# A change to a kernel

A Trainium2 kernel in raw Bass. Each change is traced through the code before it is run; then its result is given, and at the end why.

## The inputs

From the reference program:

~~~python
kernel_name = 'mk_prb_d1_jaxref_r8_94a32c'
~~~

The reference program's inputs, by name, type and shape:

~~~text
L0_attn_x: float32 [4, 1024, 128]
L0_attn_Wq: float32 [128, 128]
L0_attn_Wk: float32 [128, 64]
L0_attn_Wv: float32 [128, 64]
L0_attn_memory: float32 [64, 64]
L0_attn_memory_norm: float32 [64]
L0_attn_memory_weight: float32 [1]
L0_ffn_gw1: float32 [32, 128]
L0_ffn_gb1: float32 [32]
L0_ffn_gw2: float32 [8, 32]
L0_ffn_gb2: float32 [8]
L0_ffn_qWm: float32 [128, 128]
L0_ffn_qU: float32 [8, 128, 16]
L0_ffn_qS: float32 [8, 16]
L0_ffn_qV: float32 [8, 16, 128]
L0_ffn_qb: float32 [128]
L0_ffn_kWm: float32 [128, 128]
L0_ffn_kU: float32 [8, 128, 16]
L0_ffn_kS: float32 [8, 16]
L0_ffn_kV: float32 [8, 16, 128]
L0_ffn_kb: float32 [128]
L0_ffn_vWm: float32 [128, 128]
L0_ffn_vU: float32 [8, 128, 16]
L0_ffn_vS: float32 [8, 16]
L0_ffn_vV: float32 [8, 16, 128]
L0_ffn_vb: float32 [128]
L0_ffn_oWm: float32 [128, 128]
L0_ffn_oU: float32 [8, 128, 16]
L0_ffn_oS: float32 [8, 16]
L0_ffn_oV: float32 [8, 16, 128]
L0_ffn_ob: float32 [128]
~~~

## The kernel

This version passes the check below. Parts that the changes do not touch are left out, as marked.

~~~python
import concourse.bass as bass
from concourse import mybir
from contextlib import ExitStack
FP32 = mybir.dt.float32
BF16 = mybir.dt.bfloat16
ALU = mybir.AluOpType
ACT = mybir.ActivationFunctionType
AX = mybir.AxisListType
def attention_mix_kernel(nc, x, w_attn, w_main, u_t, v_er, s_er, b_qkv, b_o, g_w1, g_b1, g_w2, g_b2,
                         mem_aug, mem_w, ident_in, before_in, out):
    B, S, D = x.shape
    E = g_w2.shape[1]
    GH = g_w1.shape[1]
    HD = 8
    NH = D // HD
    T = S // 128
    J = 4
    HG = NH // J
    RG = 2 * HG
    RU = 2 * RG
    NG = B * RG
    NU = 2 * NG
    HQ = S // 2
    ST = HQ // 128
    GC = J * HD
    MW = D // 2 + 1
    SCALE = float(HD) ** -0.5
    EPS = 1e-5
    PARTS = 3
    TWO_ONES = 1.0 + 0x3F80 / 2 ** 23
    KR = 6 * HD
    KX = KR + 2
    Q_RUNS = [(0, 3, 0), (3, 2, 0), (5, 1, 0)]
    K_RUNS = [(0, 3, 0), (3, 2, 1), (5, 1, 2)]
    LOADS = 2 * (len(Q_RUNS) + len(K_RUNS))
    SHIFTS = 8
    JOB = 16 * PARTS
    q_parts = nc.dram_tensor("q_parts", (NG, J, PARTS, HD, S), BF16, kind="Internal").ap()
    k_parts = nc.dram_tensor("k_parts", (NG, J, PARTS, HD, S), BF16, kind="Internal").ap()
    ctx = ExitStack()
    with ctx:
        def sb(name, shape, dt=FP32):
            return ctx.enter_context(nc.sbuf_tensor(name, shape, dt))
        def sem(name):
            return ctx.enter_context(nc.semaphore(name))
# ... lines 46 to 59 left out
        ident = sb("ident", [128, 128])
        before = sb("before", [1, E, E])
# ... lines 62 to 89 left out
        a_mem = elu_e[:, :].rearrange("p (t a c) -> p t a c", t=T, a=2)
        mem_inv = sb("mem_inv", [128, 2, ST, 2])
        v_all = sb("v_all", [128, 2 * RG, T, J, HD])
        v_now = sb("v_now", [128, 2, T, J, 48])
        exp_q = sb("exp_q", [128, 2, 2, S], BF16)
        exp_k = sb("exp_k", [128, 2, 2, S], BF16)
        max_q = sb("max_q", [128, 2, J, S], BF16)
        max_k = sb("max_k", [128, 2, J, HQ], BF16)
        neg_max = sb("neg_max", [128, 2, 16])
        max_parts = sb("max_parts", [128, 2, 2, 16], BF16)
        ident_b = sb("ident_b", [128, 128], BF16)
        shift = sb("shift", [32, 2, 128], BF16)
        heads_sb = sb("heads_sb", [128, ST, J, 2, HD + 1])
        p_exp = sb("p_exp", [128, 2, J, HQ])
        pv_sb = sb("pv_sb", [128, HQ])
        sum_inv = sb("sum_inv", [128, ST, J, 2])
        ctx_all = sb("ctx_all", [128, 2 * RU, ST, GC])
        ctx_b = elu_t[:, :].rearrange("p (t d) -> p t d", t=T)
        ctx_t = sb("ctx_t", [128, S])
        mixed = sb("mixed", [128, T, D])
        psum = ctx.enter_context(nc.psum_tensor("psum", [128, 8 * 512], FP32))
        def bank(n, k=1):
            return psum[:, n * 512:(n + k) * 512]
        def slot(n):
            return bank(3 + 2 * (n % 2), 2)
        pv_bank = bank(7)
        x_first = sem("x_first")
        x_rest = sem("x_rest")
        w_first = sem("w_first")
        w_loaded = sem("w_loaded")
        init_step = sem("init_step")
        init_done = sem("init_done")
        exp_init = sem("exp_init")
# ... lines 123 to 127 left out
        xn_ready = sem("xn_ready")
# ... lines 129 to 161 left out
        exp_loaded = sem("exp_loaded")
        shift_loaded = sem("shift_loaded")
        v_staged = sem("v_staged")
        scores_ready = sem("scores_ready")
        exp_done = sem("exp_done")
        pv_done = sem("pv_done")
        pv_evac = sem("pv_evac")
        ring_full = sem("ring_full")
        ring_free = sem("ring_free")
        maxima_turned = sem("maxima_turned")
        maxima_taken = sem("maxima_taken")
        heads_turned = sem("heads_turned")
        heads_taken = sem("heads_taken")
        heads_copied = sem("heads_copied")
        top_done = sem("top_done")
        maxima_split = sem("maxima_split")
        inv_done = sem("inv_done")
        ctx_gathered = sem("ctx_gathered")
        ct_ready = sem("ct_ready")
        ct_evac = sem("ct_evac")
# ... lines 182 to 187 left out
        ACT_TAKES = 14
        GATE_STEPS = 12
        TAKE = {"x": 1, "q": 3, "k": 5, "v": 7}
        def take(name, part):
            return TAKE[name] + part % 2 + 6 * (part // 2)
        LEAD = T + T // 2 + 1
        FIRST, LAST = -LEAD, NU * T
        END = LAST + 1
        N_MAX = 2 * LAST
        K_HEADS, K_TURN, K_ACT, K_DVE = 3, 4, 7, 2
        def has_max(s):
            return 0 <= s + LEAD < LAST
        def has_scores(s):
            return 0 <= s < LAST
        def has_pv(s):
            return 0 <= s - 1 < LAST
        def turns_heads(u):
            return u % 2 == 0 and 0 <= u // 2 - 1 < NG
        def turns_maxima(u):
            return 0 <= u + 1 < NU
        A_ROW = {0: ("x", 0), 1: ("turn", 0), 2: ("turn", 1), 3: ("x", 1), 4: ("q", 0), 5: ("q", 1), 6: ("k", 0),
                 7: ("k", 1), 8: ("v", 0), 9: ("v", 1), 10: ("q", 2), 11: ("q", 3), 12: ("k", 2), 13: ("k", 3),
                 14: ("v", 2), 15: ("v", 3)}
        D_ROW = {3: ("out", 0), 4: ("hidden", 0), 5: ("logits", 0), 7: ("gates", 0), 8: ("weights", 0),
                 10: ("memory", 0), 11: ("memory", 1)}
        OF_OUTPUT = ("turn", "out", "share", "gather", "mix", "store")
        def row_of(name, b):
            r = b - 1 if name in OF_OUTPUT else b + 1
            return r if 0 <= r < B else None
        def placed(table, u):
            if 0 <= u < NU and u % RU in table:
                name, part = table[u % RU]
                r = row_of(name, u // RU)
                if r is not None:
                    return name, part, r
            return None
        score_ring, slot_ring = [], []
        for s in range(FIRST, LAST):
            u, kt = s // T, s % T
            if has_max(s):
                slot_ring += [("max", 2 * (s + LEAD)), ("max", 2 * (s + LEAD) + 1)]
            if kt == K_DVE and placed(D_ROW, u):
                slot_ring.append(("task", u))
            for j in range(J if has_scores(s) else 0):
                score_ring.append(("score", J * s + j))
                if j == 1 and kt == K_HEADS and turns_heads(u):
                    score_ring.append(("heads", u))
                if j == 1 and kt == K_TURN and turns_maxima(u):
                    score_ring.append(("turn", u))
                if j == 1 and kt == K_ACT and placed(A_ROW, u):
                    score_ring.append(("task", u))
        score_place = {entry: i for i, entry in enumerate(score_ring)}
        slot_place = {entry: i for i, entry in enumerate(slot_ring)}
        def score_bank(name, n):
            return bank(score_place[name, n] % 3)
        def max_slot(name, n):
            return slot(slot_place[name, n])
        VECTOR = {(0, 0): [[("norm", 0)], []], (0, 2): [[("norm", 1)], []], (2, 0): [[("norm", 2)], []],
# ... lines 246 to 252 left out
        SCALAR = {(6, 0): [("gate exp", 0)], (6, 1): [("neg", 0)], (6, 2): [("neg", 1)], (6, 3): [("tanh", 0)],
                  (6, 4): [("tanh", 1)], (6, 6): [("exp", 0)], (6, 7): [("exp", 1)]}
        POOL = {(0, 7): [("gather", 0)], (1, 7): [("mix", 0)], (4, 0): [("store", 0)], (5, 7): [("split", 0)],
                (7, 7): [("split", 1)], (12, 0): [("memory", 0)], (12, 3): [("split", 2)], (13, 7): [("split", 3)]}
        T_FIRST = {-13: [("hidden", 0, bank(7))], -12: [("logits", 0, bank(7))], -10: [("memory", 0, bank(0, 2))],
# ... lines 258 to 260 left out
        V_FIRST = {-13: [[("hidden", 0)], []], -12: [[("logits", 0)], [("gate", 2)]],
# ... lines 262 to 265 left out
        def load_rows(eng, dst, at0, parts, runs, done):
            for block, count, part in runs:
                at = at0 + HD * block
                eng.dma_start(dst[at:at + HD * count, :, :],
                              parts[HD * part:HD * (part + count)]).then_inc(done, 16)
        def load_exp(eng, dst, slot_no, parts, group, runs):
            for h in range(2):
                rows = parts[group].rearrange("(p h) c d s -> h (c d) p s", h=2)[h]
                load_rows(eng, dst[:, slot_no, :, :], 64 * h, rows, runs, exp_loaded)
        def load_max(eng, group):
            done = max_loaded[group % 2]
            q_rows = q_parts[group].rearrange("j c d s -> (c d) j s")
            k_rows = k_parts[group].rearrange("j c d s -> (c d) j s")
            for c in range(2):
                load_rows(eng, max_q[:, group % 2, :, :], 64 * c, q_rows, Q_RUNS, done)
                load_rows(eng, max_k[:, group % 2, :, :], 64 * c, k_rows[:, :, c * HQ:(c + 1) * HQ], K_RUNS, done)
        def store_part(eng, k, b, c, done):
            part = (part_hi[:, k, :], part_mid[:, k % 2, :], part_lo[:, k % 2, :])[c]
            dst, at = ((q_parts, c), (k_parts, PARTS - 1 - c))[k % 2]
            first = b * RG + (k // 2) * HG
            eng.dma_start(dst[first:first + HG, :, at, :, :].rearrange("g j d s -> (g j) d s"),
                          part).then_inc(done, 16)
        def load_q_half(eng, half, done):
            cols = slice(half * HQ, (half + 1) * HQ)
            rows = q_parts[0].rearrange("j c d s -> (c d) j s")
            for c in range(2):
                load_rows(eng, max_q[:, 0, :, cols], 64 * c, rows[:, :, cols], Q_RUNS, done)
        def load_first_k(eng, run, done):
            rows = k_parts[0].rearrange("j c d s -> (c d) j s")
            for c in range(2):
                load_rows(eng, max_k[:, 0, :, :], 64 * c, rows[:, :, c * HQ:(c + 1) * HQ], [run], done)
        WEIGHTS = [(w_m[:, :, :], w_main), (u_sb[:, :, :], u_t), (v_sb[:, :, :], v_er), (s_sb[:, :], s_er),
# ... lines 298 to 302 left out
        def _(sp):
            for b in range(B):
                sp.dma_start(x_all[:, b * T:(b + 1) * T, :],
                             x[b].rearrange("(t p) d -> p t d", p=128)).then_inc(x_rest if b else x_first, 16)
            for k in range(2):
                sp.wait_ge(hi_ready, 2 * k + 2)
                store_part(sp, k, 0, 0, first_stored[k][0])
                sp.wait_ge(first_step, 4 * k + 4)
                store_part(sp, k, 0, 1, first_stored[k][1])
                sp.wait_ge(first_split, 2 * k + 2)
                store_part(sp, k, 0, 2, first_stored[k][2])
            for c in range(PARTS):
                sp.wait_ge(first_stored[1][c], 16)
                load_first_k(sp, K_RUNS[PARTS - 1 - c], first_k_loaded)
            for c in range(PARTS):
                sp.wait_ge(first_stored[0][c], 16)
            load_q_half(sp, 1, second_q_loaded)
            sp.wait_ge(exp_init, 2)
            load_exp(sp, exp_q, 0, q_parts, 0, Q_RUNS)
            load_exp(sp, exp_k, 0, k_parts, 0, K_RUNS)
            load_max(sp, 1)
            def place_shift(unit):
                sp.wait_ge(maxima_taken, unit + 1)
                half, g = unit % 2, unit // 2
                for c in range(2):
                    for h in range(2):
                        row = 64 * h + KR + c
                        for p in range(2):
                            first = 16 * c + (2 * h + p) * ST
                            sp.dma_start(exp_q[row:row + 1, g % 2, p, half * HQ:(half + 1) * HQ],
                                         shift[first:first + ST, half, :]).then_inc(shift_loaded, 16)
            place_shift(0)
            for g in range(NG):
                if g + 1 < NG:
                    sp.wait_ge(scores_ready, J * 2 * T * g + 1)
                    load_exp(sp, exp_q, (g + 1) % 2, q_parts, g + 1, Q_RUNS)
                    load_exp(sp, exp_k, (g + 1) % 2, k_parts, g + 1, K_RUNS)
                place_shift(2 * g + 1)
                if g + 2 < NG:
                    sp.wait_ge(ring_full, 4 * T * (g + 1) + 1)
                    if (g + 2) % HG == 0:
                        sp.wait_ge(q_stored, JOB * ((g + 2) // HG))
                        sp.wait_ge(k_stored, JOB * ((g + 2) // HG))
                    load_max(sp, g + 2)
                if g + 1 < NG:
                    place_shift(2 * g + 2)
            for h in range(2):
                sp.wait_ge(out_summed, B + h)
                sp.dma_start(out[B - 1, h * HQ:(h + 1) * HQ].rearrange("(t p) d -> p t d", p=128),
                             mixed[:, h * ST:(h + 1) * ST, :]).then_inc(last_stored, 16)
            sp.wait_ge(last_stored, 32)
            sp.wait_ge(out_stored, 16 * (B - 1))
        @block.gpsimd
        def _(pool):
            pool.memset(half_power[:, :], -0.5).then_inc(init_step, 1)
            pool.wait_ge(init_step, 1)
            def first_root(part, k):
                pool.wait_ge(pow_in, k + 1)
                pool.tensor_tensor(rstd[:, 0, part], rstd[:, 1, part], half_power[:, part],
                                   ALU.pow).then_inc(pow_out, 1)
            first_root(slice(0, T), 0)
            pool.memset(gate_h[:, :], 0.0).then_inc(init_done, 1)
            pool.wait_ge(xn_ready, 2)
            for h in range(2):
                pool.memset(exp_k[64 * h + 32:64 * h + 64, :, :, :].bitcast(FP32), TWO_ONES).then_inc(exp_init, 1)
                pool.wait_ge(exp_init, 1 + h)
            pool.memset(v_now[:, :, :, :, :], 0.0).then_inc(init_step, 1)
            pool.wait_ge(init_step, 2)
            pool.wait_ge(w_first, 32)
            pool.tensor_copy(ident_b[:, :], ident[:, :])
            pool.memset(v_now[:, :, :, :, 2 * HD + HD:2 * HD + HD + 1], 1.0).then_inc(init_done, 1)
            pool.wait_ge(init_done, 2)
            def stage_v(g):
                b, branch = g // RG, g % RG // HG
                if g >= 2:
                    pool.wait_ge(pv_done, 2 * T * (g - 1))
                pool.wait_ge(act_took, b * ACT_TAKES + take("v", 2 * branch + 1))
                pool.tensor_copy(v_now[:, g % 2, :, :, 2 * HD:2 * HD + HD], v_all[:, g % (2 * RG), :, :, :]).then_inc(v_staged, 1)
            def split(k, b):
# ... lines 382 to 385 left out
                if b == 0:
                    for c in range(PARTS):
                        pool.wait_ge(first_stored[k % 2][c], 16)
                else:
                    pool.wait_ge(q_or_k, b * (2 * JOB) + (k // 2 - 1) * JOB)
                pool.tensor_copy(part_hi[:, k, :], full[:, k, :]).then_inc(split_step, 1)
                pool.wait_ge(split_step, n + 1)
                pool.tensor_tensor(rest[:, :], full[:, k, :], part_hi[:, k, :], ALU.subtract)
                pool.tensor_tensor(part_mid[:, k % 2, :], full[:, k, :], part_hi[:, k, :],
                                   ALU.subtract).then_inc(split_step, 1)
                pool.wait_ge(split_step, n + 2)
                pool.tensor_tensor(part_lo[:, k % 2, :], rest[:, :], part_mid[:, k % 2, :],
                                   ALU.subtract).then_inc(split_step, 1)
                pool.wait_ge(split_step, n + 3)
                for c in range(PARTS):
                    store_part(pool, k, b, c, q_or_k)
            def add_memory(b):
                am = a_mem.rearrange("p t a c -> p t (a c)")
                pool.wait_ge(memory_taken, 2 * b + 2)
                pool.wait_ge(w_loaded, 16 * len(WEIGHTS))
                pool.tensor_tensor(am, am, ob_row[:, :].unsqueeze(1).to_broadcast([128, T, D]),
                                   ALU.add).then_inc(x_step, 1)
                here = x_all[:, b * T:(b + 1) * T, :]
                pool.wait_ge(x_step, b * 2 + 1)
                pool.tensor_tensor(here, here, am, ALU.add).then_inc(x_step, 1)
            def gather(o, groups):
                for hg in groups:
                    pool.wait_ge(heads_taken, o * RG + HG + hg + 1)
                    pool.wait_ge(elu_ready, min(o + 2, B))
                    done = pool.tensor_copy(
                        ctx_b[:, :, hg * GC:(hg + 1) * GC].rearrange("p (h t) c -> p h t c", h=2),
                        ctx_all[:, (o % 2) * RU + RU // 2 + 2 * hg:(o % 2) * RU + RU // 2 + 2 * hg + 2, :, :])
                    if hg == groups[-1]:
                        done.then_inc(ctx_gathered, 1)
            def mix(o):
                pool.wait_ge(mix_ready, o + 1)
                pool.wait_ge(x_step, o * 2 + 2)
                pool.tensor_tensor(mixed[:, :, :], mixed[:, :, :], x_all[:, o * T:(o + 1) * T, :],
                                   ALU.add).then_inc(x_mixed, 1)
            def store_out(o):
                pool.wait_ge(out_summed, o + 1)
                pool.dma_start(out[o].rearrange("(t p) d -> p t d", p=128), mixed[:, :, :]).then_inc(out_stored, 16)
            def split_maxima(unit):
                pool.wait_ge(ring_free, 16 * (unit + 1))
                if unit >= 2:
                    pool.wait_ge(maxima_turned, unit - 1)
                top = max_parts[:, unit % 2, 0, :]
                pool.tensor_copy(top, neg_max[:, unit % 2, :]).then_inc(top_done, 1)
                pool.wait_ge(top_done, unit + 1)
                pool.tensor_tensor(max_parts[:, unit % 2, 1, :], neg_max[:, unit % 2, :], top,
                                   ALU.subtract).then_inc(maxima_split, 1)
            def divide_heads(group):
                pool.wait_ge(inv_done, group + 1)
                for h in range(2):
                    last = pool.tensor_tensor(
                        ctx_all[:, (2 * group + h) % (2 * RU), :, :].rearrange("p t (j d) -> p t j d", j=J),
                        heads_sb[:, :, :, h, 0:HD],
                        sum_inv[:, :, :, h].unsqueeze(3).to_broadcast([128, ST, J, HD]), ALU.mult)
                last.then_inc(heads_taken, 1)
            for c in range(PARTS):
# ... lines 446 to 453 left out
            for s in range(LAST):
                u, kt = s // T, s % T
                b, v = u // RU, u % RU
                if kt == 3 and turns_maxima(u):
# ... lines 458 to 480 left out
        def _(act):
            act.dma_start(ident[:, :], ident_in).then_inc(w_first, 16)
            act.dma_start(w_a[:, :, :], w_attn).then_inc(w_first, 16)
            for dst, src in WEIGHTS:
                act.dma_start(dst, src).then_inc(w_loaded, 16)
            act.wait_ge(w_loaded, 16 * len(WEIGHTS))
            nc.scalar.activation(mw[:, 1:2], mw[:, 0:1], ACT.Exp, scale=-1.0).then_inc(gate_exp, 1)
            def empty(name, part, b, src):
                n = take(name, part)
                half = slice((part % 2) * HQ, (part % 2 + 1) * HQ)
                branch = part // 2
                if n == 3 and b > 0:
                    act.wait_ge(q_stored, b * (2 * JOB) - JOB)
                    act.wait_ge(k_stored, b * (2 * JOB) - JOB)
                    act.wait_ge(elu_ready, b)
                act.wait_ge(to_act, b * ACT_TAKES + n)
                if name == "x":
                    nc.scalar.activation(xnt[:, half], src, ACT.Identity,
                                         accum_out=pooled[:, part:part + 1]).then_inc(act_took, 1)
                elif name == "v":
                    tiles = slice((part % 2) * ST, (part % 2 + 1) * ST)
                    first = (b % 2) * RG + branch * HG
                    heads = v_all[:, first:first + HG, tiles, :, :].rearrange("p g t j d -> p t g (j d)")
                    nc.scalar.activation(heads, src.rearrange("p (t g c) -> p t g c", t=ST, g=HG),
                                         ACT.Identity).then_inc(act_took, 1)
                else:
                    k = 2 * branch + (name == "k")
                    off = bias[:, k % 2:k % 2 + 1] if branch else 0.0
                    nc.scalar.activation(full[:, k, half], src, ACT.Identity, bias=off).then_inc(act_took, 1)
            def round_hi(name, part):
                k = int(name == "k")
                half = slice(part * HQ, (part + 1) * HQ)
                act.wait_ge(act_took, take(name, part))
                nc.scalar.activation(part_hi[:, k, half], full[:, k, half], ACT.Identity).then_inc(hi_ready, 1)
            def prepare(name, part, b):
                half = slice(part * HQ, (part + 1) * HQ)
                if name == "gate exp":
                    act.wait_ge(gate_step, b * GATE_STEPS + 2)
                    nc.scalar.activation(gate_e[:, :], logits[:, :], ACT.Exp,
                                         bias=gate_s[:, 0:1]).then_inc(gate_exp, 1)
                elif name == "neg":
                    act.wait_ge(act_took, b * ACT_TAKES + take("q", 1))
                    nc.scalar.activation(elu_a[:, half], full[:, 0, half], ACT.Relu, scale=-1.0).then_inc(neg_ready, 1)
                elif name == "tanh":
                    act.wait_ge(neg_ready, b * 2 + (part + 1))
                    nc.scalar.activation(elu_t[:, half], elu_a[:, half], ACT.Tanh, scale=-0.5)
                elif name == "exp":
                    if b > 0:
                        act.wait_ge(x_step, b * 2)
                    nc.scalar.activation(elu_e[:, half], elu_a[:, half], ACT.Exp, scale=-1.0).then_inc(tanh_ready, 1)
            def empty_turned(h, o, src):
                act.wait_ge(ct_ready, o * 2 + (h + 1))
                nc.scalar.activation(ctx_t[:, h * HQ:(h + 1) * HQ], src, ACT.Identity,
                                     bias=bias[:, 2:3]).then_inc(ct_evac, 1)
            def take_turned(u, src):
                act.wait_ge(maxima_turned, u + 2)
                if u >= 1:
                    act.wait_ge(shift_loaded, 16 * SHIFTS * u)
                nc.scalar.activation(shift[:, (u + 1) % 2, :], src[0:32, 0:128],
                                     ACT.Identity).then_inc(maxima_taken, 1)
            def take_heads(group, src):
                if group >= 1:
                    act.wait_ge(heads_taken, group)
                act.wait_ge(heads_turned, group + 1)
                nc.scalar.activation(heads_sb[:, :, :, :, :].rearrange("p t j h c -> p (t j h) c"),
                                     src.rearrange("p (n c) -> p n c", c=16)[:, :, 0:HD + 1],
                                     ACT.Identity).then_inc(heads_copied, 1)
            def evacuate(group):
                if group >= 1:
                    act.wait_ge(heads_turned, group)
                act.wait_ge(pv_done, 2 * T * (group + 1))
                nc.scalar.activation(pv_sb[:, :], pv_bank, ACT.Identity).then_inc(pv_evac, 1)
            for n, name in enumerate(("x", "q", "k")):
                for h in range(2):
                    empty(name, h, 0, bank(2 + 2 * n + h))
                    if n:
                        round_hi(name, h)
            for name in ("neg", "tanh", "exp"):
                for h in range(2):
                    prepare(name, h, 0)
            for h in range(2):
                empty("v", h, 0, bank(h))
            for s in range(FIRST, 0):
                if s == -11:
                    prepare("gate exp", 0, 0)
                for name, part, src in T_FIRST.get(s, ()):
                    if name in TAKE:
                        empty(name, part, 0, src)
                if s == K_TURN - T:
                    take_turned(-1, bank(0))
            for s in range(LAST):
                u, kt = s // T, s % T
                for j in range(J):
                    if j == 0 and s >= 2:
                        act.wait_ge(pv_done, s - 1)
                    act.wait_ge(scores_ready, J * s + j + 1)
                    nc.scalar.activation(p_exp[:, s % 2, j, :], score_bank("score", J * s + j), ACT.Exp,
                                         scale=SCALE).then_inc(exp_done, 1)
                    if j == 0 and kt == 1 and u >= 2 and u % 2 == 0:
                        evacuate(u // 2 - 1)
                    if j == 1 and kt == K_HEADS and turns_heads(u):
                        take_heads(u // 2 - 1, score_bank("heads", u))
                    if j == 1 and kt == K_TURN and turns_maxima(u):
                        take_turned(u, score_bank("turn", u))
                    if j == 1 and kt == K_ACT and placed(A_ROW, u):
                        name, part, r = placed(A_ROW, u)
                        if name == "turn":
                            empty_turned(part, r, score_bank("task", u))
                        else:
                            empty(name, part, r, score_bank("task", u))
                for name, part in SCALAR.get((u % RU, kt), ()):
                    if u // RU + 1 < B:
                        prepare(name, part, u // RU + 1)
            evacuate(NG - 1)
            take_heads(NG - 1, bank(2))
            o, hg = B - 1, HG - 1
            act.wait_ge(heads_taken, NG)
            act.wait_ge(ctx_gathered, B)
            first = (o % 2) * RU + RU // 2 + 2 * hg
            nc.scalar.activation(ctx_b[:, :, hg * GC:(hg + 1) * GC].rearrange("p (h t) c -> p h t c", h=2),
                                 ctx_all[:, first:first + 2, :, :], ACT.Identity).then_inc(ctx_gathered, 1)
            for h in range(2):
                empty_turned(h, o, bank(h))
        @block.tensor
        def _(pe):
            def taken(name, part, b):
                if name in TAKE:
                    pe.wait_ge(act_took, b * ACT_TAKES + take(name, part))
                elif name == "turn":
                    pe.wait_ge(ct_evac, b * 2 + part + 1)
                elif name == "hidden":
                    pe.wait_ge(hidden_ready, b + 1)
                elif name == "logits":
                    pe.wait_ge(gate_step, b * GATE_STEPS + 1)
                elif name == "gates":
                    pe.wait_ge(scale_taken, b + 1)
                elif name == "memory":
                    pe.wait_ge(memory_taken, b * 2 + part + 1)
                elif name == "weights":
                    pe.wait_ge(weights_ready, b + 1)
                elif name == "out":
                    pe.wait_ge(out_summed, b + 1)
            def prepare(name, part, b, dst):
                h, branch = part % 2, part // 2
                if name == "x":
                    pe.wait_ge(xn_ready, b * 2 + (h + 1))
                    for t in range(ST):
                        last = nc.tensor.transpose(dst[:, t * 128:(t + 1) * 128], xn[:, h * ST + t, :], ident[:, :])
                    last.then_inc(to_act, 1)
                elif name in ("q", "k"):
                    if branch:
                        pe.wait_ge(weights_ready, b + 1)
                    pe.wait_ge(act_took, b * ACT_TAKES + take("x", h))
                    w = (w_now if branch else w_a)[:, int(name == "k"), :]
                    nc.tensor.matmul(dst, w, xnt[:, h * HQ:(h + 1) * HQ], start=True, stop=True).then_inc(to_act, 1)
                elif name == "v":
                    w = (w_now if branch else w_a)[:, 2, :]
                    for t in range(ST):
                        rows = slice((h * ST + t) * 128, (h * ST + t + 1) * 128)
                        last = nc.tensor.matmul(dst[:, t * D:(t + 1) * D], xnt[:, rows], w, start=True, stop=True)
                    last.then_inc(to_act, 1)
                elif name == "hidden":
                    if b == 0:
                        pe.wait_ge(w_loaded, 16 * len(WEIGHTS))
                        pe.wait_ge(w_scaled, 1)
                    pe.wait_ge(act_took, b * ACT_TAKES + take("x", 1))
                    for half in range(2):
                        last = nc.tensor.matmul(dst[0:GH, 0:1], gw1[:, :], pooled[:, half:half + 1],
                                                start=(half == 0), stop=(half == 1))
                    last.then_inc(hidden_full, 1)
                elif name == "logits":
                    pe.wait_ge(hidden_ready, b + 1)
                    nc.tensor.matmul(dst[0:2 * GH, 128:128 + E], gate_h[:, :], gw2[:, :],
                                     start=True, stop=True).then_inc(logits_full, 1)
                elif name == "gates":
                    pe.wait_ge(gates_ready, b + 1)
                    nc.tensor.matmul(dst[:, 192:193], gate_rep[:, :, :].rearrange("b e r -> b (e r)"),
                                     ident[0:1, 0:1], start=True, stop=True).then_inc(gates_full, 1)
                elif name == "memory":
                    if b == 0:
                        pe.wait_ge(w_scaled, 5)
                    pe.wait_ge(elu_ready, b + 1)
                    for t in range(ST):
                        rows = slice((part * ST + t) * 128, (part * ST + t + 1) * 128)
                        last = nc.tensor.matmul(dst[:, 256 * t:256 * t + 2 * MW], elu_a[:, rows], mem_sb[:, :],
                                                start=True, stop=True)
                    last.then_inc(memory_full, 1)
                elif name == "weights":
                    pe.wait_ge(ug_ready, b + 1)
                    for w in range(4):
                        last = nc.tensor.matmul(dst[:, w * D:(w + 1) * D], v_sb[:, w, :], ug[:, w, :],
                                                start=True, stop=True)
                    last.then_inc(weights_full, 1)
                elif name == "turn":
                    pe.wait_ge(ctx_gathered, b + 1 + (b == B - 1))
                    for t in range(ST):
                        last = nc.tensor.transpose(dst[:, t * 128:(t + 1) * 128], ctx_b[:, h * ST + t, :],
                                                   ident[:, :])
                    last.then_inc(ct_ready, 1)
            def out_half(h, o, dst):
                pe.wait_ge(ct_evac, o * 2 + (h + 1))
                for t in range(ST):
                    rows = slice((h * ST + t) * 128, (h * ST + t + 1) * 128)
                    last = nc.tensor.matmul(dst[:, t * 128:(t + 1) * 128], ctx_t[:, rows], wo_all[:, o, :],
                                            start=True, stop=True)
                return last
            def score_bank_free(name, n):
                i = score_place[name, n]
                if i >= 3:
                    name, n = score_ring[i - 3]
                    if name == "score":
                        pe.wait_ge(exp_done, n + 1)
                    elif name == "task":
                        taken(*placed(A_ROW, n))
                    elif name == "heads":
                        pe.wait_ge(heads_copied, n // 2)
                    else:
                        pe.wait_ge(maxima_taken, n + 2)
            def slot_free(name, n):
                i = slot_place[name, n]
                if i >= 2:
                    name, n = slot_ring[i - 2]
                    if name == "max":
                        pe.wait_ge(ring_free, n + 1)
                    else:
                        taken(*placed(D_ROW, n))
            def maxima(s, h):
                n = 2 * (s + LEAD) + h
                mu, mt = (s + LEAD) // T, (s + LEAD) % T
                mg, half, p, t = mu // 2, mu % 2, mt // ST, mt % ST
                slot_free("max", n)
                if mt == 0 and h == 0:
                    if mg == 0:
                        pe.wait_ge((first_q_loaded, second_q_loaded)[half], 16 * (LOADS // 2))
# ... lines 715 to 724 left out
            def scores(s, j):
                u, kt = s // T, s % T
                n = J * s + j
                score_bank_free("score", n)
                g, half = u // 2, u % 2
                if kt == 0 and j == 0:
                    if half == 0:
                        pe.wait_ge(exp_loaded, 16 * LOADS * (g + 1))
                    pe.wait_ge(shift_loaded, 16 * SHIFTS * (u + 1))
                at, p = 64 * (j % 2), j // 2
                nc.tensor.matmul(score_bank("score", n), exp_k[at:at + KX, g % 2, p, kt * 128:(kt + 1) * 128],
                                 exp_q[at:at + KX, g % 2, p, half * HQ:(half + 1) * HQ],
                                 start=True, stop=True).then_inc(scores_ready, 1)
            def pv(q, side):
                u, t = q // T, q % T
                half = u % 2
                opens = t == 0 and half == 0
                if opens and side == 0:
                    return
                cols = slice(0, HQ) if opens else slice(side * (HQ // 2), (side + 1) * (HQ // 2))
                pe.wait_ge(exp_done, J * (q + 1))
                if opens:
                    if u >= 2:
                        pe.wait_ge(pv_evac, u // 2)
                    pe.wait_ge(v_staged, u // 2 + 1)
                for j in range(J):
                    v_rows = v_now[:, (u // 2) % 2, t, j, 16 * (1 - half):16 * (1 - half) + 32]
                    last = nc.tensor.matmul(pv_bank[32 * j:32 * j + 32, cols], v_rows, p_exp[:, q % 2, j, cols],
                                            start=opens, stop=(half == 1 and t == T - 1 and side == 1))
                if side == 1:
                    last.then_inc(pv_done, 1)
            def turn(u, dst):
                pe.wait_ge(maxima_split, u + 2)
                nc.tensor.matmul(dst[0:32, 0:128], max_parts[:, (u + 1) % 2, :, :].rearrange("p c n -> p (c n)"),
                                 ident_b[:, :], start=True, stop=True).then_inc(maxima_turned, 1)
            def turn_heads(group, dst):
                pe.wait_ge(pv_evac, group + 1)
                for t in range(ST):
                    last = nc.tensor.transpose(dst[:, t * 128:(t + 1) * 128], pv_sb[:, t * 128:(t + 1) * 128],
                                               ident[:, :])
                last.then_inc(heads_turned, 1)
            pe.wait_ge(w_first, 32)
            for n, name in enumerate(("x", "q", "k", "v")):
                for h in range(2):
                    prepare(name, h, 0, bank((2 + 2 * n + h) % 8))
            pe.wait_ge(act_took, 8)
            for s in range(FIRST, END):
                u, kt = s // T, s % T
                if s < 0:
                    for name, part, dst in T_FIRST.get(s, ()):
                        if (name, part) == ("memory", 1):
                            taken("memory", 0, 0)
                        elif (name, part) == ("q", 2):
                            pe.wait_ge(maxima_taken, 1)
                        elif (name, part) == ("q", 3):
                            taken("memory", 1, 0)
                        elif (name, part) == ("k", 2):
                            taken("gates", 0, 0)
                        elif (name, part) == ("k", 3):
                            taken("weights", 0, 0)
                        elif name == "v":
                            taken("q", part, 0)
                        prepare(name, part, 0, dst)
                if s == 0:
                    pe.wait_ge(act_took, ACT_TAKES)
                if s == K_TURN - T:
                    taken("memory", 1, 0)
                    turn(-1, bank(0))
                if has_scores(s):
                    scores(s, 0)
                    scores(s, 1)
                if has_max(s):
                    maxima(s, 0)
                if has_scores(s):
                    if kt == K_HEADS and turns_heads(u):
                        score_bank_free("heads", u)
                        turn_heads(u // 2 - 1, score_bank("heads", u))
                    if kt == K_TURN and turns_maxima(u):
                        score_bank_free("turn", u)
                        turn(u, score_bank("turn", u))
                    if kt == K_ACT and placed(A_ROW, u):
                        score_bank_free("task", u)
                        prepare(*placed(A_ROW, u), score_bank("task", u))
                if has_pv(s):
                    pv(s - 1, 0)
                if has_scores(s):
                    scores(s, 2)
                    scores(s, 3)
                if has_max(s):
                    maxima(s, 1)
                if has_pv(s):
                    pv(s - 1, 1)
                if kt == K_DVE and placed(D_ROW, u):
                    slot_free("task", u)
                    name, part, r = placed(D_ROW, u)
# ... lines 820 to 829 left out
            for h in range(2):
                out_half(h, B - 1, bank(5 + h)).then_inc(moe_ready, 1)
        @block.vector
        def _(dve):
            def statistics(part):
                for t in range(part.start, part.stop):
                    last = nc.vector.bn_stats(bn_st[:, t, :], x_all[:, t, :])
                last.then_inc(ln_step, 1)
            def variance(part, k):
                dve.wait_ge(ln_step, 5 * k + 1)
                for t in range(part.start, part.stop):
                    last = nc.vector.bn_aggr(bn_mv[:, t, :], bn_st[:, t, :])
                last.then_inc(ln_step, 1)
                dve.wait_ge(ln_step, 5 * k + 2)
                nc.vector.tensor_scalar(rstd[:, 1, part], bn_mv[:, part, 1], EPS, None, ALU.add).then_inc(pow_in, 1)
            def inverse_root(part, k):
                first, var, tmp = (rstd[:, i, part] for i in range(3))
                dve.wait_ge(pow_out, k + 1)
                nc.vector.tensor_tensor(tmp, first, first, ALU.mult).then_inc(ln_step, 1)
                dve.wait_ge(ln_step, 5 * k + 3)
                nc.vector.tensor_tensor(tmp, tmp, var, ALU.mult).then_inc(ln_step, 1)
                dve.wait_ge(ln_step, 5 * k + 4)
                nc.vector.tensor_scalar(tmp, tmp, -0.5, 1.5, ALU.mult, ALU.add).then_inc(ln_step, 1)
                dve.wait_ge(ln_step, 5 * k + 5)
                nc.vector.tensor_tensor(first, first, tmp, ALU.mult).then_inc(ln_done, 1)
                dve.wait_ge(ln_done, k + 1)
            def normalise(j, b):
                for t in (2 * j, 2 * j + 1):
                    at = b * T + t
                    last = nc.vector.tensor_scalar(xn[:, t, :], x_all[:, at, :], bn_mv[:, at, 0:1],
                                                   rstd[:, 0, at:at + 1], ALU.subtract, ALU.mult)
                if j % 2:
                    last.then_inc(xn_ready, 1)
# ... lines 863 to 872 left out
            for n in range(4):
# ... lines 874 to 877 left out
                nc.vector.tensor_tensor(first_rest[:, half], full[:, k, half], part_hi[:, k, half],
                                        ALU.subtract).then_inc(first_step, 1)
                dve.wait_ge(first_step, 2 * n + 1)
                nc.vector.tensor_copy(part_mid[:, k, half], first_rest[:, half]).then_inc(first_step, 1)
                dve.wait_ge(first_step, 2 * n + 2)
                nc.vector.tensor_tensor(part_lo[:, k, half], first_rest[:, half], part_mid[:, k, half],
                                        ALU.subtract).then_inc(first_split, 1)
            variance(rows, 1)
            dve.wait_ge(w_loaded, 16 * len(WEIGHTS))
# ... lines 887 to 895 left out
            nc.vector.tensor_scalar(weighted, weighted, mw[:, 2:3], None, ALU.mult).then_inc(w_scaled, 1)
            def gate(i, b, src=None):
                if i == 1:
                    dve.wait_ge(logits_full, b + 1)
# ... lines 900 to 930 left out
                if i <= GATE_STEPS:
                    step.then_inc(gate_step, 1)
            def prepare(name, part, b, src=None):
                if name == "norm":
                    normalise(part, b)
# ... lines 936 to 994 left out
            def work(table, key, point, b):
                for name, part in table.get(key, ((), ()))[point]:
                    r = row_of(name, b)
                    if r is not None:
                        prepare(name, part, r)
            def first_work(s, point):
                for name, part in V_FIRST.get(s, ((), ()))[point]:
                    src = [dst for n, q, dst in T_FIRST.get(s, ()) if (n, q) == (name, part)]
                    prepare(name, part, 0, *src)
            def maximum(s, h):
                n = 2 * (s + LEAD) + h
                mu, mt = (s + LEAD) // T, (s + LEAD) % T
                col = 8 * h + mt
                if mt == 0 and h == 0 and mu >= 2:
                    dve.wait_ge(maxima_split, mu - 1)
                dve.wait_ge(ring_full, n + 1)
                nc.vector.tensor_reduce(neg_max[:, mu % 2, col:col + 1], max_slot("max", n), AX.X, ALU.max,
                                        negate=True).then_inc(ring_free, 1)
            def invert_sums(group):
                dve.wait_ge(heads_copied, group + 1)
                if group >= 1:
                    dve.wait_ge(heads_taken, group)
                nc.vector.reciprocal(sum_inv[:, :, :, :], heads_sb[:, :, :, :, HD]).then_inc(inv_done, 1)
# ... lines 1018 to 1045 left out
def kernel(**inputs):
# ... lines 1047 to 1051 left out
    E, D, R = a["ffn_qU"].shape
    kv = a["attn_Wk"].shape[1]
    hd = 8
    def twice(w):
        return np.repeat(w.reshape(D, kv // hd, hd), 2, axis=1).reshape(D, D)
# ... lines 1057 to 1080 left out
    for name, v in arrays.items():
        v = np.ascontiguousarray(v)
        maps[f"in_{name}"] = v
        args.append(nc.dram_tensor(f"in_{name}", v.shape, mybir.dt.from_np(v.dtype), kind="ExternalInput").ap())
    out = nc.dram_tensor("out_0", a["attn_x"].shape, mybir.dt.float32, kind="ExternalOutput").ap()
# ... lines 1086 to 1089 left out
~~~

## The check

Each version is built for the chip and then run in the instruction-level simulator with its race detector on. The run must end, and the outputs must be finite and agree with the reference within bounds. A version can fail by a data race, a semaphore race, a deadlock, NaN or inf, wrong values, a read of memory that it has not written, or a refusal by the build. The simulator fills memory that was never written with NaN and refuses most reads of bytes that still belong to an earlier tile.

## Change 1, to the kernel above

~~~diff
--- before.py
+++ after.py
@@ -33,7 +33,7 @@
     Q_RUNS = [(0, 3, 0), (3, 2, 0), (5, 1, 0)]
     K_RUNS = [(0, 3, 0), (3, 2, 1), (5, 1, 2)]
     LOADS = 2 * (len(Q_RUNS) + len(K_RUNS))
-    SHIFTS = 8
+    SHIFTS = 4
     JOB = 16 * PARTS
     q_parts = nc.dram_tensor("q_parts", (NG, J, PARTS, HD, S), BF16, kind="Internal").ap()
     k_parts = nc.dram_tensor("k_parts", (NG, J, PARTS, HD, S), BF16, kind="Internal").ap()
@@ -96,9 +96,9 @@
         max_q = sb("max_q", [128, 2, J, S], BF16)
         max_k = sb("max_k", [128, 2, J, HQ], BF16)
         neg_max = sb("neg_max", [128, 2, 16])
-        max_parts = sb("max_parts", [128, 2, 2, 16], BF16)
-        ident_b = sb("ident_b", [128, 128], BF16)
-        shift = sb("shift", [32, 2, 128], BF16)
+        max_rows = sb("max_rows", [128, 2, 128], BF16)
+        max_parts = max_rows[:, :, 0:32].rearrange("p u (n c t) -> p u n c t", n=4, c=2)
+        shift = sb("shift", [128, 2, 128], BF16)
         heads_sb = sb("heads_sb", [128, ST, J, 2, HD + 1])
         p_exp = sb("p_exp", [128, 2, J, HQ])
         pv_sb = sb("pv_sb", [128, HQ])
@@ -169,7 +169,7 @@
         ring_full = sem("ring_full")
         ring_free = sem("ring_free")
         maxima_turned = sem("maxima_turned")
-        maxima_taken = sem("maxima_taken")
+        rows_cleared = sem("rows_cleared")
         heads_turned = sem("heads_turned")
         heads_taken = sem("heads_taken")
         heads_copied = sem("heads_copied")
@@ -194,7 +194,7 @@
         FIRST, LAST = -LEAD, NU * T
         END = LAST + 1
         N_MAX = 2 * LAST
-        K_HEADS, K_TURN, K_ACT, K_DVE = 3, 4, 7, 2
+        K_HEADS, K_ACT, K_DVE = 3, 7, 2
         def has_max(s):
             return 0 <= s + LEAD < LAST
         def has_scores(s):
@@ -232,8 +232,6 @@
                 score_ring.append(("score", J * s + j))
                 if j == 1 and kt == K_HEADS and turns_heads(u):
                     score_ring.append(("heads", u))
-                if j == 1 and kt == K_TURN and turns_maxima(u):
-                    score_ring.append(("turn", u))
                 if j == 1 and kt == K_ACT and placed(A_ROW, u):
                     score_ring.append(("task", u))
         score_place = {entry: i for i, entry in enumerate(score_ring)}
@@ -322,15 +320,18 @@
             load_exp(sp, exp_k, 0, k_parts, 0, K_RUNS)
             load_max(sp, 1)
             def place_shift(unit):
-                sp.wait_ge(maxima_taken, unit + 1)
                 half, g = unit % 2, unit // 2
-                for c in range(2):
-                    for h in range(2):
-                        row = 64 * h + KR + c
-                        for p in range(2):
-                            first = 16 * c + (2 * h + p) * ST
-                            sp.dma_start(exp_q[row:row + 1, g % 2, p, half * HQ:(half + 1) * HQ],
-                                         shift[first:first + ST, half, :]).then_inc(shift_loaded, 16)
+                sp.wait_ge(maxima_split, unit + 1)
+                if unit >= 2:
+                    sp.wait_ge(shift_loaded, 16 * SHIFTS * (unit - 1))
+                sp.dma_start(shift[:, half, :], max_rows[:, half, :],
+                             transpose=True).then_inc(maxima_turned, 16)
+                sp.wait_ge(maxima_turned, 16 * (unit + 1))
+                for h in range(2):
+                    for p in range(2):
+                        row, first = 64 * h + KR, 8 * (2 * h + p)
+                        sp.dma_start(exp_q[row:row + 2, g % 2, p, half * HQ:(half + 1) * HQ],
+                                     shift[first:first + 8, half, :]).then_inc(shift_loaded, 16)
             place_shift(0)
             for g in range(NG):
                 if g + 1 < NG:
@@ -362,14 +363,14 @@
                                    ALU.pow).then_inc(pow_out, 1)
             first_root(slice(0, T), 0)
             pool.memset(gate_h[:, :], 0.0).then_inc(init_done, 1)
+            pool.memset(max_rows[:, :, :], 0.0).then_inc(rows_cleared, 1)
+            pool.wait_ge(rows_cleared, 1)
             pool.wait_ge(xn_ready, 2)
             for h in range(2):
                 pool.memset(exp_k[64 * h + 32:64 * h + 64, :, :, :].bitcast(FP32), TWO_ONES).then_inc(exp_init, 1)
                 pool.wait_ge(exp_init, 1 + h)
             pool.memset(v_now[:, :, :, :, :], 0.0).then_inc(init_step, 1)
             pool.wait_ge(init_step, 2)
-            pool.wait_ge(w_first, 32)
-            pool.tensor_copy(ident_b[:, :], ident[:, :])
             pool.memset(v_now[:, :, :, :, 2 * HD + HD:2 * HD + HD + 1], 1.0).then_inc(init_done, 1)
             pool.wait_ge(init_done, 2)
             def stage_v(g):
@@ -428,12 +429,12 @@
             def split_maxima(unit):
                 pool.wait_ge(ring_free, 16 * (unit + 1))
                 if unit >= 2:
-                    pool.wait_ge(maxima_turned, unit - 1)
-                top = max_parts[:, unit % 2, 0, :]
-                pool.tensor_copy(top, neg_max[:, unit % 2, :]).then_inc(top_done, 1)
+                    pool.wait_ge(maxima_turned, 16 * (unit - 1))
+                top = max_parts[:, unit % 2, :, 0, :]
+                found = neg_max[:, unit % 2, :].rearrange("p (n t) -> p n t", n=4)
+                pool.tensor_copy(top, found).then_inc(top_done, 1)
                 pool.wait_ge(top_done, unit + 1)
-                pool.tensor_tensor(max_parts[:, unit % 2, 1, :], neg_max[:, unit % 2, :], top,
-                                   ALU.subtract).then_inc(maxima_split, 1)
+                pool.tensor_tensor(max_parts[:, unit % 2, :, 1, :], found, top, ALU.subtract).then_inc(maxima_split, 1)
             def divide_heads(group):
                 pool.wait_ge(inv_done, group + 1)
                 for h in range(2):
@@ -532,12 +533,6 @@
                 act.wait_ge(ct_ready, o * 2 + (h + 1))
                 nc.scalar.activation(ctx_t[:, h * HQ:(h + 1) * HQ], src, ACT.Identity,
                                      bias=bias[:, 2:3]).then_inc(ct_evac, 1)
-            def take_turned(u, src):
-                act.wait_ge(maxima_turned, u + 2)
-                if u >= 1:
-                    act.wait_ge(shift_loaded, 16 * SHIFTS * u)
-                nc.scalar.activation(shift[:, (u + 1) % 2, :], src[0:32, 0:128],
-                                     ACT.Identity).then_inc(maxima_taken, 1)
             def take_heads(group, src):
                 if group >= 1:
                     act.wait_ge(heads_taken, group)
@@ -566,8 +561,6 @@
                 for name, part, src in T_FIRST.get(s, ()):
                     if name in TAKE:
                         empty(name, part, 0, src)
-                if s == K_TURN - T:
-                    take_turned(-1, bank(0))
             for s in range(LAST):
                 u, kt = s // T, s % T
                 for j in range(J):
@@ -580,8 +573,6 @@
                         evacuate(u // 2 - 1)
                     if j == 1 and kt == K_HEADS and turns_heads(u):
                         take_heads(u // 2 - 1, score_bank("heads", u))
-                    if j == 1 and kt == K_TURN and turns_maxima(u):
-                        take_turned(u, score_bank("turn", u))
                     if j == 1 and kt == K_ACT and placed(A_ROW, u):
                         name, part, r = placed(A_ROW, u)
                         if name == "turn":
@@ -692,10 +683,8 @@
                         pe.wait_ge(exp_done, n + 1)
                     elif name == "task":
                         taken(*placed(A_ROW, n))
-                    elif name == "heads":
+                    else:
                         pe.wait_ge(heads_copied, n // 2)
-                    else:
-                        pe.wait_ge(maxima_taken, n + 2)
             def slot_free(name, n):
                 i = slot_place[name, n]
                 if i >= 2:
@@ -753,10 +742,6 @@
                                             start=opens, stop=(half == 1 and t == T - 1 and side == 1))
                 if side == 1:
                     last.then_inc(pv_done, 1)
-            def turn(u, dst):
-                pe.wait_ge(maxima_split, u + 2)
-                nc.tensor.matmul(dst[0:32, 0:128], max_parts[:, (u + 1) % 2, :, :].rearrange("p c n -> p (c n)"),
-                                 ident_b[:, :], start=True, stop=True).then_inc(maxima_turned, 1)
             def turn_heads(group, dst):
                 pe.wait_ge(pv_evac, group + 1)
                 for t in range(ST):
@@ -774,9 +759,7 @@
                     for name, part, dst in T_FIRST.get(s, ()):
                         if (name, part) == ("memory", 1):
                             taken("memory", 0, 0)
-                        elif (name, part) == ("q", 2):
-                            pe.wait_ge(maxima_taken, 1)
-                        elif (name, part) == ("q", 3):
+                        elif name == "q":
                             taken("memory", 1, 0)
                         elif (name, part) == ("k", 2):
                             taken("gates", 0, 0)
@@ -787,9 +770,6 @@
                         prepare(name, part, 0, dst)
                 if s == 0:
                     pe.wait_ge(act_took, ACT_TAKES)
-                if s == K_TURN - T:
-                    taken("memory", 1, 0)
-                    turn(-1, bank(0))
                 if has_scores(s):
                     scores(s, 0)
                     scores(s, 1)
@@ -799,9 +779,6 @@
                     if kt == K_HEADS and turns_heads(u):
                         score_bank_free("heads", u)
                         turn_heads(u // 2 - 1, score_bank("heads", u))
-                    if kt == K_TURN and turns_maxima(u):
-                        score_bank_free("turn", u)
-                        turn(u, score_bank("turn", u))
                     if kt == K_ACT and placed(A_ROW, u):
                         score_bank_free("task", u)
                         prepare(*placed(A_ROW, u), score_bank("task", u))
~~~

### Trace

1. The diff, in order.
 - `SHIFTS` goes from 8 to 4.
 - SBUF: `max_rows` [128,2,128] BF16 is added with `max_parts` as a view of its columns 0:32, `ident_b` goes, and `shift` grows to 128 partitions.
 - Semaphores: `maxima_taken` goes and `rows_cleared` comes.
 - `K_TURN` and the "turn" entries leave the score ring.
 - `place_shift` gets a DMA transpose and four two-row DMAs.
 - Pool: a memset of `max_rows` is added; the `w_first` wait and the `ident_b` copy go; `split_maxima` gets a new layout and counts `maxima_turned` in 16s.
 - ACT loses `take_turned`. PE loses `turn` and its calls. The T_FIRST wait for ("q", 2) becomes `taken("memory", 1, 0)`.

2. Sizes. `neg_max` has 16 columns with `col = 8 * h + mt`, so T=8, S=1024, HQ=512, ST=4 and LEAD=13. Per partition, 128 + 256 bytes become 512, while `shift` keeps 512. Growth is 128 bytes and the total cannot be formed from the printed lines.

3. Do the values land in the right rows? A column of `neg_max` is 8h+4p+t = 4n+t with n=2h+p. `found` splits it as (n, t). The view puts part c at column 8n+4c+t. After transposition, row 8n+4c+t of `shift` holds 128 queries. The DMA takes rows 8n..8n+7, 1024 elements, into `exp_q[row:row + 2, ..., 512 columns]`. The first four rows fill row 48 with c=0, and the next four fill row 49 with c=1. For h=1, p=1 that is first=24, rows 24..31, into partitions 112 and 113. The old code read 16c+4n, so the content is equal.

4. Are the operands of that DMA legal? Both sides take partitions from dim 0: source 8 x 128, destination 2 x 512. The Trainium skill's DMA page warns about a non-leading SBUF dim that steps partitions; neither written pattern has one. The old call already paired [4,128] with [1,512], so unequal shapes of equal count are accepted there. How the builder reconciles 8 with 2 is not shown, and a little risk stays.

5. Is the transpose legal? It is issued from SP, moves 2-byte elements, has 128 partitions and 128 columns, and writes SBUF. The slot offset `half` is 256 bytes, a multiple of 32. The base address of `shift` comes from the allocator and is not printed. All printed transposing DMAs are on SP, and each is followed by `sp.wait_ge(maxima_turned, 16 * (unit + 1))`, so two never overlap. The "two transposing streams" hazard does not arise.

6. Are all 128 columns of `max_rows` written before the first read? Pool runs `memset(max_rows) ... rows_cleared`, waits for 1, then later `split_maxima(0)` writes columns 0:32. `top_done` is awaited before the subtract, which increments `maxima_split`. SP waits for `maxima_split >= unit + 1`. Columns 32:127 are zeros already complete. No NaN, and no race between memset and copy.

7. Can `split_maxima(unit)` overwrite what a transpose still reads? It waits for `maxima_turned >= 16 * (unit - 1)`. For unit 2 that is 16, transpose 0 in full. Transpose 1 is issued only after SP itself has seen 16, so no later increment can fill the count. For the last unit NU-1 the same recurrence holds.

8. Can `shift_loaded` be met by a mixture? Four DMAs per unit share it, total 64 per unit. PE waits for 64(u+1) at s=8u. Suspect: `place_shift(u+1)` issues while unit u's DMAs are in flight, since ACT no longer gates it. It needs `maxima_split >= u+2`, hence `ring_free >= 16(u+2)`, hence maxima n=16(u+2)-1, which PE issues at s+13=8u+15, s=8u+2. PE passed its wait for 64(u+1) at s=8u, before that. For u=0: the wait for 64 at s=0, the last maxima of unit 1 at s=2. For u=3: the wait for 256 at s=24, the maxima at s=26. For the final pair, u=NU-2 behaves alike. Thus unit u has fully landed before unit u+1 adds anything, and neither PE's wait nor SP's wait for 64(unit-1) is ambiguous.

9. Reuse of `shift` and `exp_q`. Transpose 2 overwrites slot 0, after shift DMAs 0 are known complete by the SP wait for 64. The rows of `exp_q` written by unit u+1 were last read by scores of unit u-3; the matmul at s=8u+2 completes later than those, as MATMULs complete in program order. Rows 48 and 49 are disjoint from the 48 rows `load_exp` writes.

10. Pool now depends on SP through `maxima_turned`: is there a cycle? Pool's split of unit 4 needs transpose 2. Its maxima come at s up to 26, and PE passed the shift wait of unit 2 at s=16, which already implies transpose 2. So the new wait adds nothing that PE did not already need. SP's waits for `ring_full` and `q_stored` stand before the same `place_shift` calls as before. The first split is in omitted lines and its call is not altered.

11. The score ring. PE and ACT both compute banks from `score_ring`, so removal shifts both equally. With "turn" gone, `else: pe.wait_ge(heads_copied, n // 2)` covers only "heads": u=2 gives 1, group 0. The tail uses bank(2) for heads, but `turn_heads` waits for `pv_evac` NG, and ACT issues that after all its loop work. Fixed banks stay safe.

12. The lead-in. T_FIRST is partly omitted. The old ("q", 2) waited for `maxima_taken` 1, which followed PE's own `taken("memory", 1, 0)` and the turn in bank 0. With no turn, the new wait covers memory's banks directly. At s=0, `act_took` 14 covers the rest.

13. Removed `pool.wait_ge(w_first, 32)`: the printed Pool code reads `ident` nowhere else, and `ob_row` has its own `w_loaded` wait. No printed line still uses `ident_b` or `maxima_taken`; omitted Pool lines cannot be judged.

14. Weighing. No printed line leads to a fault. The riskiest new access is the early `place_shift(u+1)` sharing `shift_loaded`, closed by `pool.wait_ge(ring_free, 16 * (unit + 1))` together with PE's wait at kt 0. Remaining doubt is the 8-to-2 partition reshape and the base alignment of the transpose. The forecast is a pass.

Verdict before the run: it passes the check (chance of passing: 79 in 100).

### Result

The version passed the check. It also gave the right result on a Trainium2 chip.

## Why change 1 passed

A near version failed with a data race:

~~~text
RaceCondition: Serialization hazard (Pool instruction with Q7 core 2 writing SBUF partitions 32-47 then Pool instruction with Q7 core 0 writing SBUF partitions 32-47): the earlier instruction is Pool instruction #9 and engine Pool is only synchronized with Pool instructions through #7 when the current instruction issues; two Q7 cores both reading, or both writing, the same 16 SBUF partitions at the same time can corrupt data and hang the Pool engine (seen on trn2 hardware). Make the Pool engine wait for the earlier instruction's completion before it issues the current one.
Earlier instruction:
I-1441 :  PL Memset out=[dt.bfloat16@max_rows_set:[[256, 128], [1, 256]]] mode=Const constant=0 
[cut]
~~~

From that version to this one:

~~~diff
--- before.py
+++ after.py
@@ -170,4 +170,5 @@
         ring_free = sem("ring_free")
         maxima_turned = sem("maxima_turned")
+        rows_cleared = sem("rows_cleared")
         heads_turned = sem("heads_turned")
         heads_taken = sem("heads_taken")
@@ -363,5 +364,6 @@
             first_root(slice(0, T), 0)
             pool.memset(gate_h[:, :], 0.0).then_inc(init_done, 1)
-            pool.memset(max_rows[:, :, :], 0.0)
+            pool.memset(max_rows[:, :, :], 0.0).then_inc(rows_cleared, 1)
+            pool.wait_ge(rows_cleared, 1)
             pool.wait_ge(xn_ready, 2)
             for h in range(2):
~~~

The easiest place to break was the added Pool memset. `pool.memset(max_rows[:, :, :], 0.0)` starts at partition 0, so Q7 core 2 writes partitions 32-47. The next printed Pool compute instruction is `pool.memset(exp_k[64 * h + 32:64 * h + 64, ...])`. With h=0 it starts at partition 32, so core 0 writes 32-47. The buffers differ, but the partitions are the same. Pool program order does not keep two cores apart, and `pool.wait_ge(xn_ready, 2)` waits on Vector work, not on the Pool memset.

The passing version ends the memset with `.then_inc(rows_cleared, 1)` and issues `pool.wait_ge(rows_cleared, 1)` before the `exp_k` memset. The near version lacked exactly these. Its message names the `max_rows` Memset as the earlier instruction, core 2 against core 0 on partitions 32-47, with Pool synchronized only through #7 while the memset is #9. The later instruction is cut, so the `exp_k` memset with h=0 is the likely partner.

The deciding rule comes from the message: two cores both writing the same 16 partitions need a completion wait. The skill's GPSIMD page supports it by saying that consecutive Pool instructions are no barrier between cores. The later start changes, from 32 to 96 and back to 0 at `v_now`, are covered by `pool.wait_ge(exp_init, 1 + h)`.

The trace in hindsight. The forecast was right, but the trace missed the risk that the near version failed on. Step 6 quotes `rows_cleared` and tests it only as protection of `max_rows`' own bytes; the memset's neighbour `exp_k` and its start at partition 32 were never compared. Step 14 ranked `shift_loaded` as the riskiest access; that argument recounts correctly (16(u+2) increments, s=8u+2), but does not touch the Q7 hazard.

The pass and the chip run settle the doubts in steps 4 and 5: the 8-by-128 to 2-by-512 DMA is accepted, and the transpose's base alignment is good. Step 12 rested partly on the omitted T_FIRST lines, steps 6 and 13 on omitted Pool lines.

To carry over. When a Pool compute instruction is added, compare its start partition and range with those of its Pool neighbours, even for different buffers: where different Q7 cores would write the same 16 partitions, look for a wait on the earlier instruction's own completion.
